# A change to a kernel

A Trainium2 kernel in raw Bass. Each change is traced through the code before it is run; then its result is given, and at the end why.

## The inputs

From the reference program:

~~~python
kernel_name = 'mk_decoder_postln_d2_seqx_r8_7ba2c5'
~~~

The reference program's inputs, by name, type and shape:

~~~text
x: float32 [4, 256, 128]
ctx_512: float32 [4, 1601, 64]
L0_attn_Wq: float32 [128, 128]
L0_attn_bq: float32 [128]
L0_attn_Wk: float32 [128, 128]
L0_attn_bk: float32 [128]
L0_attn_Wv: float32 [128, 128]
L0_attn_bv: float32 [128]
L0_attn_Wo: float32 [128, 128]
L0_attn_bo: float32 [128]
L0_xattn_Wk: float32 [128, 128]
L0_xattn_bk: float32 [128]
L0_xattn_Wq: float32 [128, 128]
L0_xattn_bq: float32 [128]
L0_xattn_Wv: float32 [128, 128]
L0_xattn_bv: float32 [128]
L0_xattn_Wck: float32 [64, 128]
L0_xattn_bck: float32 [128]
L0_xattn_Wcq: float32 [128, 128]
L0_xattn_bcq: float32 [128]
L0_xattn_Wcv: float32 [64, 128]
L0_xattn_bcv: float32 [128]
L0_xattn_Wp: float32 [128, 128]
L0_xattn_bp: float32 [128]
L0_ffn_Wg: float32 [8, 128]
L0_ffn_W1: float32 [8, 256, 128]
L0_ffn_b1: float32 [8, 256]
L0_ffn_W2: float32 [8, 256, 128]
L0_ffn_b2: float32 [8, 256]
L0_ffn_W3: float32 [8, 128, 256]
L0_ffn_b3: float32 [8, 128]
L1_attn_w_in: float32 [128, 256]
L1_attn_b_in: float32 [256]
L1_attn_w_gx: float32 [8, 32, 16]
L1_attn_b_gx: float32 [128]
L1_attn_w_ga: float32 [8, 32, 16]
L1_attn_b_ga: float32 [128]
L1_attn_a_real_param: float32 [128]
L1_attn_a_imag_param: float32 [128]
L1_attn_w_out: float32 [256, 128]
L1_attn_b_out: float32 [128]
L1_xattn_Wq: float32 [128, 128]
L1_xattn_bq: float32 [128]
L1_xattn_Wk: float32 [64, 128]
L1_xattn_bk: float32 [128]
L1_xattn_Wv: float32 [64, 128]
L1_xattn_bv: float32 [128]
L1_ffn_w1_w: float32 [512, 128]
L1_ffn_w1_s: float32 [512]
L1_ffn_w2_w: float32 [512, 128]
L1_ffn_w2_s: float32 [512]
L1_ffn_h1_w: float32 [512, 512]
L1_ffn_h1_s: float32 [512]
L1_ffn_h2_w: float32 [512, 512]
L1_ffn_h2_s: float32 [512]
L1_ffn_w3_w: float32 [128, 512]
L1_ffn_w3_s: float32 [128]
~~~

## The kernel

This version passes the check below. Parts that the changes do not touch are left out, as marked.

~~~python
from contextlib import ExitStack
import numpy as np
import concourse.bass as bass
from concourse import mybir
ALU = mybir.AluOpType
ACT = mybir.ActivationFunctionType
AX = mybir.AxisListType
F32 = mybir.dt.float32
BF16 = mybir.dt.bfloat16
F32R = mybir.dt.float32r
U32 = mybir.dt.uint32
NB, TQ, C = 4, 256, 128
T = NB * TQ
H, HD = 16, 8
TK, CC = 1601, 64
# ... lines 16 to 24 left out
E, DFF = 8, 256
HID = 512
CH = 512
NCH = T // CH
# ... lines 29 to 41 left out
EXP_LN = "natural_log_exp_and_others"
# ... lines 43 to 51 left out
def decoder_program(nc, a, out):
    persistent = ExitStack()
    with persistent:
        def keep(name, shape, dt=F32):
            return persistent.enter_context(nc.sbuf_tensor(name, shape, dt))
# ... lines 57 to 59 left out
        def sems(stack, *names):
            made = [sem_owner[0].enter_context(nc.semaphore(n)) for n in names]
            if sem_owner[0] is first_sems:
                first_named.extend(made)
            return made
        X = keep("X", [C, T])
        R = keep("R", [C, T])
# ... lines 67 to 69 left out
        col = {n: biases[:, i:i + 1] for i, n in enumerate(BIAS_COLUMNS)}
# ... lines 71 to 76 left out
        def ln_parts(stack, tag, psum_c, psum_v, r_ready, apart=False, buffers=None, first=0):
            sq, lnv, rstd = buffers or [stack.enter_context(nc.sbuf_tensor(f"{tag}_{n}", [C, T], F32)) for n in ("sq", "ln", "rstd")]
            centred, squared, var_ready, lnv_ready, rstd_ready, x_ready = sems(
# ... lines 80 to 109 left out
        later = {n: keep(f"w_{n}", a[n].shape) for n in ("wg", "iota")}
        slots_scope = ExitStack()
        persistent.enter_context(slots_scope)
        def slot(name, shape, dt):
            return slots_scope.enter_context(nc.sbuf_tensor(name, shape, dt))
# ... lines 115 to 121 left out
        def held(scope, name, shape, dt=F32):
            return scope.enter_context(nc.sbuf_tensor(name, shape, dt))
# ... lines 124 to 139 left out
        with ExitStack() as st:
# ... lines 141 to 166 left out
            ld_masks, later_in, raw_in, *parts_left = (persistent.enter_context(nc.semaphore(n)) for n in (
# ... lines 168 to 234 left out
            pe_ln, pe_ln2, act_ln, act_ln2, dve_ln, x_ready = ln_parts(st, "ln1", by_chunk[:, :, 0], by_chunk[:, :, 1], g_r,
                                                                       buffers=(qsq, *ln1_buffers))
# ... lines 237 to 255 left out
            with nc.Block() as block:
                @block.sync
                def _(sp):
# ... lines 259 to 281 left out
                    def load_split(kind, m):
# ... lines 283 to 285 left out
                        for e in range(2):
                            row = 16 * g + HD * e
                            dst = ks[s][head_rows(e)] if kind == "ks" else qq[s][head_rows(e), ("qc", "qs").index(kind)]
# ... lines 289 to 451 left out
                def _(pe):
# ... lines 453 to 639 left out
                    def half(h):
# ... lines 641 to 694 left out
                    def keep_clock(count):
                        constant = masks_b[:].rearrange("p i h n -> p (i h n)")
                        for i in range(count):
                            pe.matmul(ps[:, 0, :], constant[:, 0:128], constant[:, 0:512], start=True, stop=True)
# ... lines 699 to 723 left out
                def _(act):
# ... lines 725 to 731 left out
                    for c in range(NCH):
                        for i, (dst, bias) in enumerate(((qt, "bq0"), (kt, "bk0"))):
                            act.wait_ge(g_qk, 2 * c + i + 1)
                            act.activation(dst[:, c * CH:(c + 1) * CH], ps[:, 4 + 2 * c + i, :], ACT.Identity,
                                           bias=col[bias]).then_inc(g_qk_sb, 1)
                    def high(j):
# ... lines 738 to 743 left out
                        else:
                            act.activation(parts_of(j)[0], ps[:, j % 2, 0:w], ACT.Identity,
                                           bias=col[x_bias[kind]]).then_inc(j_hi, 1)
# ... lines 747 to 819 left out
                def _(dve):
# ... lines 821 to 827 left out
                    def own_values(c):
                        dve.wait_ge(g_v, c + 1)
                        dve.tensor_tensor(v0[:, 4 * c:4 * c + 4, 0:C], ps[:, 2 + c, :].rearrange("p (t n) -> p t n", t=4),
                                          bv0.unsqueeze(1).to_broadcast([128, 4, C]), ALU.add).then_inc(g_v_sb, 1)
# ... lines 832 to 834 left out
                    def rest(j):
# ... lines 836 to 844 left out
                        else:
                            dve.scalar_tensor_tensor(out=rem[:, j % 2, 0:w], in0=ps[:, j % 2, 0:w], scalar=col[x_bias[kind]],
                                                     in1=high, op0=ALU.add, op1=ALU.subtract).then_inc(j_rem, 1)
# ... lines 848 to 851 left out
                    def values(n):
                        dve.wait_ge(v_ps, n + 1)
                        if values_order[n][0] == "x":
                            b = values_order[n][1]
                            dve.tensor_tensor(vss[:, b], ps[:, 2 + n % 2, 0:2 * H * VW].rearrange(
                                "p (t g n) -> p g t n", t=2, g=NG), bv_x.rearrange("p (g n) -> p g n", g=NG).unsqueeze(
                                    2).to_broadcast([128, NG, 2, 4 * VW]), ALU.add).then_inc(v_sb, 1)
# ... lines 859 to 863 left out
                    def divide(b):
# ... lines 865 to 868 left out
                        dve.tensor_tensor(o_tok[:, 2 * b:2 * b + 2, :], o[:, :, 0:C],
                                          rden[:, 2 * b:2 * b + 2].unsqueeze(2).to_broadcast([128, 2, C]),
                                          ALU.mult).then_inc(g_otok, 1)
                    def residual(c):
                        dve.wait_ge(g_wo, c + 1)
                        dve.scalar_tensor_tensor(out=R[:, c * CH:(c + 1) * CH], in0=ps[:, 5 + 2 * c, :],
                                                 scalar=col["bo0"], in1=X[:, c * CH:(c + 1) * CH],
                                                 op0=ALU.add, op1=ALU.add).then_inc(g_r, 1)
# ... lines 877 to 910 left out
                    def reduce_half(m, i):
# ... lines 912 to 914 left out
                        if i < 12:
                            jt, c = i // 3, i % 3
                            dve.tensor_reduce(pm[:, m % 2, c, :, jt], banks, AX.X, ALU.max).then_inc(s1_read, 1)
                        elif i == 12:
                            dve.tensor_reduce(pm[:, m % 2, 3, :, :], banks[:, :, 0:4 * KLAST].rearrange("p e (i n) -> p e i n", i=4),
                                              AX.X, ALU.max).then_inc(s1_read, 1)
                        else:
                            t = i - 13
                            w = 128 * (t + 1)
                            dve.tensor_reduce(nm[:, :, 1, :].rearrange("p e (j t) -> p e j t", t=2)[:, :, :, t],
                                              banks[:, :, 0:2 * w].rearrange("p e (j n) -> p e j n", j=2),
                                              AX.X, ALU.max, negate=True).then_inc(s1_read, 1)
# ... lines 927 to 943 left out
                    def projected(c):
                        at = slice(c * CH, (c + 1) * CH)
                        dve.wait_ge(proj, c + 1)
                        dve.scalar_tensor_tensor(out=R[:, at], in0=ps[:, 4 + c, :], scalar=col["bp"], in1=X[:, at],
                                                 op0=ALU.add, op1=ALU.add).then_inc(b3_r, 1)
                    def last_normalise(n):
# ... lines 950 to 953 left out
                        dve.tensor_tensor(o, o, last_bc, ALU.mult).then_inc(last_scaled, 1)
                        dve.wait_ge(last_scaled, 2 * i + 2)
                        dve.tensor_tensor(o[:, 0:TQ], o[:, 0:TQ], o[:, TQ:2 * TQ], ALU.add).then_inc(last_ys, 1)
# ... lines 957 to 976 left out
        def right(name, shape, dt=F32):
            return persistent.enter_context(nc.sbuf_tensor(name, shape, dt, side="right"))
# ... lines 979 to 981 left out
        up_in, down_in = ([persistent.enter_context(nc.semaphore(f"{n}_in{s}")) for s in range(2)] for n in ("up", "down"))
        sem_owner[0] = persistent
        emit_rest(nc, a, out, keep, sems, first_sems, first_named, ln_parts, X, R, ctx_t, col, (outputs_scope, slots_scope), later,
                  (up_w, down_w, exp_bias, up_in, down_in, exp_scr), b3, comb_scr, ctx_scr)
def emit_rest(nc, a, out, keep, sems, first_sems, first_named, ln_parts, X, R, ctx_t, col, scopes, later, experts, b3,
# ... lines 987 to 995 left out
        for part in range(2):
            src = parts_of_all[part, bass.ds(e, 1), :, 2 * DFF:].rearrange("o p n -> (o p) n")
            sp.dma_start(down_w[s][part][:].bitcast(F32), src).then_inc(down_in[s], 16)
    for scope in scopes:
# ... lines 1000 to 1008 stand in the diff
            return st.enter_context(nc.sbuf_tensor(name, shape, dt))
        wg, ident, iota = (later[n] for n in ("wg", "ident", "iota"))
        top = sb("top", [128, 8, 8])
        idx = sb("idx", [128, 8, 8], U32)
        idxf = sb("idxf", [128, 8, 8])
        w12 = sb("w12", [128, 8, 4])
        w2 = sb("w2", [128, 8, 1])
        c1 = sb("c1", [128, 8, E])
        c2 = sb("c2", [128, 8, E])
        comb = sb("comb", [128, 8, E])
        comb_t = sb("comb_t", [E, T])
        NF = DFF // 128
        comb_bc = [sb(f"comb_bc{s}", [128, T]) for s in range(2)]
        sg = sb("sg", [128, 2, CH])
        hv = sb("hv", [128, 2, CH])
        whole = sb("whole4", [128, 4, CH])
        hh = [sb(f"hh_{part}", [128, 4, CH], F32R) for part in ("high", "low")]
        xa = [sb(f"x4_{part}", [C, T], F32R) for part in ("high", "low")]
        ln_buffers = [sb(f"ln_{n}", [C, T]) for n in ("sq", "ln", "rstd")]
        ps = st.enter_context(nc.psum_tensor("ps4", [128, 8, 512], F32))
        (r_kept, gates, chain, expd, combs, comb_ps, comb_sb, first_ps, stored) = sems(
            st, "r_kept", "gates", "b3_chain", "expd", "combs", "comb_ps", "comb_sb", "first_ps", "stored")
        comb_in = sems(st, "comb_in0", "comb_in1")
        (x_high, x_low, full_done, high_done, later_in, gv_ready, sg_done, hv_done, h_done, w3_done, out_done, r_ready) = sems(
            st, "b4_x_high", "b4_x_low", "b4_full", "b4_high", "b4_later", "gv_ready", "sg_done", "hv_done", "h_done", "w3_done", "moe_out", "b4_r")
# ... lines 1034 to 1044 stand in the diff
                for s in range(2):
                    load_up(sp, s, s)
                    load_down(sp, s, s)
                def load_comb(e, s):
                    sp.dma_start(comb_bc[s][:], comb_scr[bass.ds(e, 1), :].to_broadcast([128, T])).then_inc(comb_in[s], 16)
# ... lines 1050 to 1053 left out
                with sp.Fori(1, E // 2) as i:
                    for s in range(2):
                        sp.wait_ge(gv_ready, i * (2 * NT) + (s - 1) * NT)
                        sp.wait_ge(full_done, i * (2 * NT) + (s - 1) * NT)
                        load_up(sp, i * 2 + s, s)
                        load_comb(i * 2 + s, s)
                        sp.wait_ge(w3_done, i * (2 * NT) + (H_FREE + (s - 1) * NT))
                        load_down(sp, i * 2 + s, s)
            @block.gpsimd
            def _(pool):
# ... lines 1064 to 1067 left out
                for n in LATER:
                    pool.dma_start(later[n][:], a[n]).then_inc(later_in, 16)
                pool.dma_start(ctx_2[:].bitcast(F32), ctx_scr.rearrange("part p b n -> (part p) b n")).then_inc(later_in, 16)
                for n, weight in in_context.items():
                    pool.dma_start(weight, a[n]).then_inc(later_in, 16)
                pool.wait_ge(later_in, 16 * (len(LATER) + 1 + len(in_context)))
            @block.tensor
            def _(pe):
                pe.sem_inc(w3_done, H_FREE)
                def route(c):
                    for t in range(4 * c, 4 * c + 4):
                        last = pe.matmul(GATES[:, t, :], X[:, t * 128:(t + 1) * 128], wg[:], start=True, stop=True)
                    last.then_inc(gates, 1)
# ... lines 1081 to 1083 left out
                def weights():
                    pe.wait_ge(combs, 1)
                    for c in range(NCH):
# ... lines 1087 to 1089 left out
                        last.then_inc(first_ps, 1)
# ... lines 1091 to 1094 left out
                def biases():
                    for c in range(NCH):
                        pe.wait_ge(comb_sb, c + 1)
                        pe.matmul(ps[:, 4 + c, :], b3[:], comb_t[:, c * CH:(c + 1) * CH], start=True, stop=False,
                                  skip_group_check=True)
                def passes(o, weight, x, start):
                    pe.matmul(o, weight[0], x[0], start=start, stop=False, skip_group_check=True)
# ... lines 1102 to 1108 stand in the diff
                    for m in range(2):
                        at = m * DFF + f * 128
                        last = passes(ps[:, 2 * m + k % 2, :], [w[:, at:at + 128] for w in up_w[s]],
# ... lines 1112 to 1118 stand in the diff
                    passes(ps[:, 4 + c, :], [w[:, f * 128:(f + 1) * 128] for w in down_w[s]], [h[:, k, :] for h in hh],
                           False).then_inc(w3_done, 1)
                def expert(i, s, before):
                    pe.wait_ge(up_in[s], i * 48 + 48)
                    for k in range(NT):
                        if before is None and k < NCH:
                            if k == 1:
                                pe.wait_ge(x2_ready, 1)
                                route(1)
                            pe.wait_ge(x_high, k + 1)
                            pe.wait_ge(x_low, k + 1)
                        up(i, s, k)
                        if before is None and k == NCH - 1:
                            weights()
                        if before is None and k == NT - 1:
                            biases()
                        if k == NT - 1:
                            down(i, s, 0)
                        elif before:
# ... lines 1138 to 1153 stand in the diff
                def x_part(c):
                    at = slice(c * CH, (c + 1) * CH)
                    act.activation(xa[0][:, at], X[:, at], ACT.Copy).then_inc(x_high, 1)
                x_part(0)
                act_ln2_c(1)
                act_ln2_v(1)
                act.wait_ge(x2_ready, 1)
                x_part(1)
                act.wait_ge(chain, DIFFERENCE)
# ... lines 1163 to 1169 stand in the diff
                                   bias=exp_bias[s][:, f:f + 1]).then_inc(sg_done, 1)
# ... lines 1171 to 1177 stand in the diff
                        gate(i, s, k)
                        if first and k == 1:
                            for c in range(NCH):
# ... lines 1181 to 1197 stand in the diff
                dve.sem_inc(hv_done, GV_FREE)
                def x_part(c):
                    at = slice(c * CH, (c + 1) * CH)
                    dve.wait_ge(x_high, c + 1)
                    dve.tensor_tensor(xa[1][:, at], X[:, at], xa[0][:, at], ALU.subtract).then_inc(x_low, 1)
# ... lines 1203 to 1205 left out
                def link(ins):
                    count[0] += 1
                    ins.then_inc(chain, 1)
                def linked(back=0):
                    dve.wait_ge(chain, count[0] - back)
                dve.wait_ge(gates, 2)
# ... lines 1212 to 1221 left out
                dve.wait_ge(expd, 1)
                link(dve.tensor_scalar(w12[:, :, 2:3], w12[:, :, 1:2], 1.0, None, ALU.add))
                linked(1)
                link(dve.tensor_tensor(c1[:], iota[:].rearrange("p (t e) -> p t e", t=8),
                                       idxf[:, :, 0:1].to_broadcast([128, 8, E]), ALU.is_equal))
                linked(1)
                link(dve.reciprocal(w12[:, :, 3:4], w12[:, :, 2:3]))
                link(dve.tensor_tensor(c2[:], iota[:].rearrange("p (t e) -> p t e", t=8),
                                       idxf[:, :, 1:2].to_broadcast([128, 8, E]), ALU.is_equal))
                linked(1)
                link(dve.tensor_tensor(w2[:], w12[:, :, 1:2], w12[:, :, 3:4], ALU.mult))
                link(dve.tensor_tensor(c1[:], c1[:], w12[:, :, 3:4].to_broadcast([128, 8, E]), ALU.mult))
                linked(1)
                link(dve.tensor_tensor(c2[:], c2[:], w2[:].to_broadcast([128, 8, E]), ALU.mult))
# ... lines 1236 to 1252 stand in the diff
                                      ALU.mult).then_inc(full_done, 1)
                def low_part(i, s, k):
                    dve.wait_ge(high_done, i * (2 * NT) + (s * NT + k + 1))
                    dve.tensor_tensor(hh[1][:, k, :], whole[:, k, :], hh[0][:, k, :],
                                      ALU.subtract).then_inc(h_done, 1)
# ... lines 1258 to 1260 left out
                for c in range(NCH):
# ... lines 1262 to 1264 left out
                for k in range(2):
                    scaled(0, 0, k)
                low_part(0, 0, 0)
                for k in range(2, NT):
# ... lines 1269 to 1290 stand in the diff
    with ExitStack() as st:
        def sb(name, shape, dt=F32):
# ... lines 1293 to 1302 stand in the diff
        total = sb("total6", [128, 2, 2, TQ])
        shift = sb("shift6", [128, 2, TQ])
        osb = sb("osb6", [128, 2, TQ])
        high_w, low_w = ({n: sb(f"{part}_{n}", a[n].shape, F32R) for n in FFN_WEIGHTS} for part in ("high", "low"))
        with ExitStack() as whole_scope:
            ffn_w = {n: whole_scope.enter_context(nc.sbuf_tensor(f"w_{n}", a[n].shape, F32))[:] for n in ("w12", "w3")}
        hidden_parts = [sb(f"hidden{i}", [128, NM, CH], F32R) for i in range(3)]
        ln_buffers = [sb(f"ln456_{n}", [C, T]) for n in ("sq", "ln", "rstd")]
# ... lines 1311 to 1322 stand in the diff
                                                                           buffers=ln_buffers)
        wq = later["wq6"]
        wk = later["wk6"]
        ones = later["ones6"]
        ctx_k = later["ctx_k"]
        wv, ident = later["wv6"], later["ident"]
        qk_high, qk_low = qk[:, 0, :], qk[:, 1, :]
        bkq = sb("bkq6", [128, 2 * NB])
        nm = sb("nm6", [128, 2 * NB])
        nm_b = sb("nm_b6", [128, 2 * NB])
        rden, att = (later["carry"][:, i * 2 * TQ:(i + 1) * 2 * TQ].rearrange("p (s q) -> p s q", s=2) for i in range(2))
        (q_ps, q_sb, qk_ps, qk_sb, s1_ready, s1_red, row_ps, row_sb, s2_ready, exp_done, av_done, o_sb, fin_ps,
         drec, added, att_done, r_ready, split, ffn_in, bkq_sb, nm_done, filled, qk_part, weight_high, bkq_ps) = sems(st, *[f"b6_{n}" for n in (
             "q_ps", "q_sb", "qk_ps", "qk_sb", "s1_ready", "s1_red", "row_ps", "row_sb", "s2_ready", "exp_done",
             "av_done", "o_sb", "fin_ps", "drec", "added", "att_done", "r", "split", "ffn_in", "bkq_sb", "nm_done", "filled", "qk_part", "weight_high", "bkq_ps")])
        pe_ln5, pe_ln5_v, act_ln5, act_ln5_v, dve_ln5, x5_ready = ln_parts(st, "ln5", s1[:, 0:2, :], s1[:, 2:4, :], r_ready,
                                                                   buffers=ln_buffers)
# ... lines 1340 to 1359 left out
        (x_split, full_done, high_done, g1_done, g2_done, up_ps, sg_done, ha_done, h1_ps, hb_done, h2_ps, hc_done, y_ps, r7_ready, stored) = sems(
            st, *[f"b7_{n}" for n in ("x_split", "full_done", "high_done", "g1_done", "g2_done", "up_ps", "sg_done", "ha_done", "h1_ps", "hb_done", "h2_ps", "hc_done", "y_ps",
                                      "r", "stored")])
        pe_ln, pe_ln2, act_ln, _, dve_ln, x_ready, act_log, act_exp = ln_parts(
            st, "ln6", ps[:, 4:6, :], ps[:, 6:8, :], r7_ready, apart=True, buffers=ln_buffers)
        tiles = [(c, m) for c in range(NCH) for m in range(NM)]
        with nc.Block() as block:
            @block.sync
            def _(sp):
                for c in range(NCH):
                    sp.wait_ge(x_ready, c + 1)
                    sp.dma_start(out[:, c * CH:(c + 1) * CH], X[:, c * CH:(c + 1) * CH]).then_inc(stored, 16)
                sp.wait_ge(stored, 16 * NCH)
            @block.gpsimd
            def _(pool):
                pool.wait_ge(states_ps, NCH)
                for n in ffn_w:
                    pool.dma_start(ffn_w[n], a[n]).then_inc(ffn_in, 16)
                pool.wait_ge(ffn_in, 16 * len(ffn_w))
                for k, (c, m) in enumerate(tiles):
                    pool.wait_ge(high_done, k + 1)
                    pool.tensor_tensor(ha[c][1][:, m, :], whole[:, k % 4, :], ha[c][0][:, m, :],
# ... lines 1382 to 1399 stand in the diff
                        pe.matmul(ps[:, 7, 0:3 * C], wgate[:, 0, 0, :], wgate_row, start=True, stop=True)
                pe.matmul(ps[:, 0, 0:C], later["wq6_t"][:], wk[:], start=True, stop=True)
                pe.matmul(ps[:, 0, C:C + 1], wk[:], col["bq6"], start=True, stop=True).then_inc(qk_w_ps, 1)
                def state_products(c, parts):
                    for i in parts:
                        pe.wait_ge(chain[c], PRODUCTS + i + 3)
                        last = pe.matmul(ps[:, 4 + c, :], wout[:, i // 2, :], v[("t1", "t2", "t5", "t6")[i]][:, c * CH:(c + 1) * CH],
                                         start=(i == 0), stop=(i == 3))
                        if i == 3:
                            last.then_inc(states_ps, 1)
                def query_products(c, bank):
                    pe.wait_ge(x4_ready, c + 1)
                    pe.matmul(ps[:, bank, :], qk_w[:, 0:C], X[:, c * CH:(c + 1) * CH], start=True, stop=True).then_inc(qk_ps, 1)
# ... lines 1413 to 1418 left out
                def queries(c, bank):
                    pe.matmul(ps[:, bank, :], wq[:], X[:, c * CH:(c + 1) * CH], start=True, stop=True).then_inc(q_ps, 1)
                def query_major(b, t):
                    n = 2 * b + t
                    if t == 0:
                        pe.wait_ge(qk_sb, 1 + b // (NB // NCH))
# ... lines 1425 to 1432 left out
                def max_row(b):
# ... lines 1434 to 1436 left out
                    if b == 1:
                        pe.wait_ge(bkq_sb, NCH)
# ... lines 1439 to 1456 left out
                def outputs(b, p):
                    k = b * PAIRS + p
                    pe.wait_ge(exp_done, k + 1)
                    for t in range(2 * p, min(2 * p + 2, NKT)):
                        m = 128 if t < NKT - 1 else KLAST
                        side = slice(CC * (t % 2), CC * (t % 2 + 1))
# ... lines 1463 to 1480 left out
                        done = passes(ps[:, UP[k % len(UP)][i], :], (high_w["w12"][:, i, :], low_w["w12"][:, i, :]), m,
                                      [part[c][:] for part in xa], True, True)
                    done.then_inc(up_ps, 1)
                pe.wait_ge(gate_sb, 2 * NCH)
# ... lines 1485 to 1507 stand in the diff
                for b in range(NB):
                    for p in range(PAIRS):
                        if p + 1 < PAIRS:
                            scores_t(b, p + 1)
# ... lines 1512 to 1517 left out
                        if b == 0 and p == 3:
                            pe.wait_ge(qk_sb, NCH)
# ... lines 1520 to 1563 left out
                for c in range(NCH):
# ... lines 1565 to 1567 left out
                                      [part[:, i, :] for part in hc[c]], i == 0, i == NM - 1)
                    done.then_inc(y_ps, 1)
                pe_ln(0)
                pe_ln(1)
                pe_ln2(0)
# ... lines 1573 to 1596 stand in the diff
                    act.activation(v["nrm"][:, s], v["ga"][:, s], ACT.Exp, scale=sp_[:, 6:7]).then_inc(mags, 1)
                    act.activation(v["mag"][:, s], v["ga"][:, s], ACT.Exp, scale=sp_[:, 5:6]).then_inc(mags, 1)
                for c in range(NCH):
                    s = slice(c * CH, (c + 1) * CH)
                    act.wait_ge(nrm_in, 2 * c + 2)
                    act.activation(v["nrm"][:, s], v["nrm"][:, s], ACT.Sqrt).then_inc(nrm_out, 1)
                act.preload_act_table(ACT.Sin)
                for c in range(NCH):
                    s = slice(c * CH, (c + 1) * CH)
# ... lines 1606 to 1616 stand in the diff
                act.activation(qk_w[:], ps[:, 0, 0:C + 1], ACT.Copy).then_inc(qk_w_sb, 1)
                act_ln4(0)
                act_ln4_v(0)
                def queries(c, bank):
                    act.wait_ge(q_ps, c + 1)
                    act.activation(q[:, c * CH:(c + 1) * CH], ps[:, bank, :], ACT.Identity, bias=col["bq6"]).then_inc(q_sb, 1)
# ... lines 1623 to 1627 left out
                def shifts(k):
# ... lines 1629 to 1631 left out
                    if k < 2:
                        act.wait_ge(*((qk_sb, 1), (r4_ready, NCH))[k])
# ... lines 1634 to 1639 left out
                for b in range(NB):
                    for p in range(PAIRS):
# ... lines 1642 to 1648 left out
                        act.activation(prob[0:m, k % RING].rearrange("p i q -> p (i q)")[:, 0:w], s2[0:m, k % 2, 0:w],
                                       ACT.Exp).then_inc(exp_done, 1)
# ... lines 1651 to 1668 left out
                for k, (c, m) in enumerate(tiles):
# ... lines 1670 to 1672 left out
                    act.activation(sg[:, k % 2, :], ps[:, UP[k % len(UP)][0], :], ACT.Silu, scale=col[f"s1_{m}"]).then_inc(sg_done, 1)
# ... lines 1674 to 1679 left out
                def gelus(scale, banks, ready, done, read, read_before):
                    for k, (c, m) in enumerate(tiles):
# ... lines 1682 to 1686 left out
                        act.activation(whole[:, k % 4, :], ps[:, banks[k % 2], :], ACT.Gelu,
                                       scale=col[f"{scale}_{m}"]).then_inc(done, 1)
# ... lines 1689 to 1692 left out
                act.preload_act_table_set("natural_log")
                act_ln(0)
                act_ln(1)
                act_log(0)
                act_log(1)
                act.preload_act_table_set(EXP_LN)
                act_exp(0)
# ... lines 1700 to 1712 stand in the diff
                    count[c] += 1
                def last_step(c):
                    dve.wait_ge(chain[c], count[c])
                def before_last(c):
# ... lines 1717 to 1723 stand in the diff
                    last_step(c)
                    step(c, dve.tensor_tensor(w["t1"], w["tau"], w["tk"], ALU.subtract))
                    last_step(c)
                    step(c, dve.tensor_scalar(w["thi"], w["t1"], ROUND12, ROUND12, ALU.add, ALU.subtract))
                    last_step(c)
                    step(c, dve.tensor_tensor(w["tlo"], w["t1"], w["thi"], ALU.subtract))
                    before_last(c)
                    step(c, dve.tensor_tensor_scan(w["chi"], w["carry"], w["thi"], 0.0, ALU.mult, ALU.add))
                    before_last(c)
                    step(c, dve.tensor_tensor_scan(w["clo"], w["carry"], w["tlo"], 0.0, ALU.mult, ALU.add))
                    before_last(c)
                    step(c, dve.tensor_scalar(w["tk"], w["chi"], ROUND, ROUND, ALU.add, ALU.subtract))
# ... lines 1736 to 1738 left out
                    step(c, dve.tensor_tensor(w["tau"], w["t1"], w["clo"], ALU.add))
                    assert count[c] == THETA
                def norms(c):
                    w = by_chunk[c]
                    dve.wait_ge(mags, 2 * c + 2)
                    dve.memset(w["mag"][:, ::TQ], 0.0)
                    dve.tensor_scalar(w["t2"], w["nrm"], -1.0, 1.0, ALU.mult, ALU.add).then_inc(nrm_in, 1)
                    dve.wait_ge(nrm_in, 2 * c + 1)
                    dve.tensor_scalar(w["nrm"], w["t2"], 1e-6, None, ALU.max).then_inc(nrm_in, 1)
                def inputs(c):
                    w = by_chunk[c]
                    dve.wait_ge(nrm_out, c + 1)
                    step(c, dve.tensor_tensor(w["gx"], w["nrm"], w["gx"], ALU.mult))
                    last_step(c)
                    step(c, dve.tensor_tensor(w["xre"], w["xre"], w["gx"], ALU.mult))
                    step(c, dve.tensor_tensor(w["xim"], w["xim"], w["gx"], ALU.mult))
                    assert count[c] == INPUTS
                def states(c):
                    w = by_chunk[c]
                    dve.wait_ge(trig, 3 * c + 3)
                    step(c, dve.scalar_tensor_tensor(out=w["sn"], in0=w["s"], scalar=2.0, in1=w["c"], op0=ALU.mult, op1=ALU.mult))
# ... lines 1760 to 1775 left out
                    dve.tensor_tensor_scan(w["xre"], w["mag"], w["t1"], 0.0, ALU.mult, ALU.add).then_inc(chain[c], 1)
# ... lines 1777 to 1779 left out
                    dve.tensor_tensor_scan(w["xim"], w["mag"], w["t3"], 0.0, ALU.mult, ALU.add).then_inc(chain[c], 1)
# ... lines 1781 to 1793 left out
                def output(c):
                    dve.wait_ge(states_ps, c + 1)
                    dve.scalar_tensor_tensor(out=R[:, c * CH:(c + 1) * CH], in0=ps[:, 4 + c, :], scalar=col["b_out"],
                                             in1=X[:, c * CH:(c + 1) * CH], op0=ALU.add, op1=ALU.add).then_inc(r4_ready, 1)
                def split_x(c):
                    at = slice(c * CH, (c + 1) * CH)
                    dve.wait_ge(x5_ready, c + 1)
                    dve.tensor_copy(xa[0][c][:], X[:, at]).then_inc(x_split, 1)
                    dve.wait_ge(x_split, 2 * c + 1)
                    dve.tensor_tensor(xa[1][c][:], X[:, at], xa[0][c][:], ALU.subtract).then_inc(x_split, 1)
                def split_qk(c, bank):
                    at = slice(c * CH, (c + 1) * CH)
                    dve.wait_ge(qk_ps, c + 1)
                    dve.tensor_scalar(qk_high[:, at], ps[:, bank, :], qk_w[:, C:C + 1], None, ALU.add).then_inc(qk_part, 1)
                    dve.wait_ge(qk_part, c + 1)
                    dve.scalar_tensor_tensor(out=qk_low[:, at], in0=ps[:, bank, :], scalar=qk_w[:, C:C + 1], in1=qk_high[:, at],
                                             op0=ALU.add, op1=ALU.subtract).then_inc(qk_sb, 1)
                def add(b, p):
                    k = b * PAIRS + p
                    dve.wait_ge(exp_done, k + 1)
                    if p == 1:
                        if b >= 2:
                            dve.wait_ge(fin_ps, b - 1)
                        dve.tensor_tensor(total[:, b % 2], prob[:, (k - 1) % RING], prob[:, k % RING], ALU.add).then_inc(added, 1)
                    elif p:
                        dve.wait_ge(added, (PAIRS - 1) * b + p - 1)
                        rows, sides = (slice(0, 128), slice(0, 2)) if p < PAIRS - 1 else (slice(0, KLAST), slice(0, 1))
                        dve.tensor_tensor(total[rows, b % 2, sides], total[rows, b % 2, sides], prob[rows, k % RING, sides],
                                          ALU.add).then_inc(added, 1)
# ... lines 1823 to 1825 left out
                def maxima(b, tiles):
# ... lines 1827 to 1833 left out
                    if t:
                        dve.wait_ge(bkq_sb, 1 + b // (NB // NCH))
# ... lines 1836 to 1859 left out
                for b in range(NB):
# ... lines 1861 to 1882 left out
                    dve.tensor_tensor(att[:, b % 2, :], fin[:, 0:TQ], rden[:, b % 2, :], ALU.mult).then_inc(att_done, 1)
# ... lines 1884 to 1887 left out
                    if b % 2:
                        last.then_inc(r_ready, 1)
# ... lines 1890 to 1921 left out
LATER = ("win", "wgate", "wout", "carry", "wq6", "wq6_t", "wk6", "wv6", "ones6", "ctx_k")
FFN_WEIGHTS = ("w12", "h1w", "h2w", "w3")
BIAS_COLUMNS = ("bq0", "bk0", "bo0", "bks", "bqs", "bqc", "bp", "eps", "a_real", "one", "b_in0", "b_in1", "bgx", "bga",
                "half_pi", "a_imag", "b_out", "bq6", "bk6", "bv6", *[f"{n}_{m}" for n in ("s1", "s2", "sh1", "sh2") for m in range(4)], "s3")
def laid_out(i):
# ... lines 1927 to 1945 left out
    def value_bias(name):
        bias = value_columns(f[name][None])
# ... lines 1948 to 1976 left out
    gates = np.zeros((2, 2 * C, C), f4)
# ... lines 1978 to 2017 left out
~~~

## The check

Each version is built for the chip and then run in the instruction-level simulator with its race detector on. The run must end, and the outputs must be finite and agree with the reference within bounds. A version can fail by a data race, a semaphore race, a deadlock, NaN or inf, wrong values, a read of memory that it has not written, or a refusal by the build. The simulator fills memory that was never written with NaN and refuses most reads of bytes that still belong to an earlier tile. The race detector takes semaphore waits and drains, with what follows from them, as order. Queue order serves between TensorE's matmuls and transposes, except in the row-tile case below; on another engine it does not order a compute instruction's write after an earlier compute instruction's read, whatever the distance. It also counts as data races, when nothing orders them, two engines on one PSUM bank and 32-partition quadrant, reads included; two matmuls from different row tiles of one tiling mode into one bank and quadrant; and two Pool instructions in which different Q7 cores both read or both write the same 16 partitions, the cores being counted from each operand's start partition. A wait on an engine's compute instruction covers its earlier compute instructions. Most reads of SBUF or PSUM bytes last written under another tensor's name are refused, padding included.

## Change 1, to the kernel above

~~~diff
--- before.py
+++ after.py
@@ -1000,9 +1000,12 @@
         scope.close()
     later.update({n: keep(f"w_{n}", a[n].shape) for n in LATER})
     ctx_2 = keep("ctx_2", [2 * CC, NB, TKE], F32R)
+    sp_ = keep("sp_", [C, 8])
     NM = HID // 128
     def over_context(tensor, n, dt):
         return tensor[:].bitcast(dt).rearrange("p b k -> p (b k)")[:, n * NM * CH:(n + 1) * NM * CH].rearrange("p (m n) -> p m n", m=NM)
+    x_scope = ExitStack()
+    x_first = {n: x_scope.enter_context(nc.sbuf_tensor(f"r_{n}", [C, T], F32)) for n in ("xre", "xim")}
     in_context = {n: over_context(ctx_t, 1 + i, F32) for i, n in enumerate(("h1w", "h2w"))}
     with ExitStack() as st:
         def sb(name, shape, dt=F32):
@@ -1034,11 +1037,14 @@
         pe_ln2_c, pe_ln2_v, act_ln2_c, act_ln2_v, dve_ln2, x2_ready = ln_parts(
             st, "ln2", ps[:, 4:6, :], ps[:, 6:8, :], r_kept, buffers=ln_buffers, first=1)
         pe_ln, pe_ln2, act_ln, act_ln2, dve_ln, x_ready = ln_parts(
-            st, "ln3", ps[:, 0:2, :], ps[:, 2:4, :], r_ready, buffers=ln_buffers)
+            st, "ln3", ps[:, 6:8, :], ps[:, 4:6, :], r_ready, buffers=ln_buffers)
         GV_FREE, H_FREE = 2, 4
         GATES, FIRST, TURNED = ps[:, 6, 0:8 * E].rearrange("p (t e) -> p t e", t=8), ps[:, 6:8, :], ps[0:E, 4:6, :]
         tiles = [(f, c) for f in range(NF) for c in range(NCH)]
+        chunk_tiles = [(f, c) for c in range(NCH) for f in range(NF)]
         NT = len(tiles)
+        def tile(i, s, k):
+            return (chunk_tiles if isinstance(i, int) and i == E // 2 - 1 and s == 1 else tiles)[k]
         with nc.Block() as block:
             @block.sync
             def _(sp):
@@ -1102,7 +1108,7 @@
                     pe.matmul(o, weight[0], x[1], start=False, stop=False, skip_group_check=True)
                     return pe.matmul(o, weight[1], x[0], start=False, stop=True, skip_group_check=True)
                 def up(i, s, k):
-                    f, c = tiles[k]
+                    f, c = tile(i, s, k)
                     done = i * (2 * NT) + (s * NT + k + 1)
                     pe.wait_ge(sg_done, done)
                     pe.wait_ge(hv_done, done)
@@ -1112,7 +1118,7 @@
                                       [x[:, c * CH:(c + 1) * CH] for x in xa], True)
                     last.then_inc(gv_ready, 1)
                 def down(i, s, k):
-                    f, c = tiles[k]
+                    f, c = tile(i, s, k)
                     pe.wait_ge(h_done, i * (2 * NT) + (s * NT + k + 1))
                     if k == 0:
                         pe.wait_ge(down_in[s], i * 32 + 32)
@@ -1138,16 +1144,23 @@
                             down(*before, k + 1)
                 expert(0, 0, None)
                 expert(0, 1, (0, 0))
-                with pe.Fori(1, E // 2) as i:
+                with pe.Fori(1, E // 2 - 1) as i:
                     expert(i, 0, (i - 1, 1))
                     expert(i, 1, (i, 0))
-                for k in range(1, NT):
-                    down(E // 2 - 1, 1, k)
-                pe.wait_ge(r_ready, 2)
+                last = E // 2 - 1
+                expert(last, 0, (last - 1, 1))
+                expert(last, 1, (last, 0))
+                for k in range(1, NT - 1):
+                    down(last, 1, k)
                 pe_ln(0)
+                down(last, 1, NT - 1)
+                pe_ln2(0)
                 pe_ln(1)
-                pe_ln2(0)
                 pe_ln2(1)
+                pe.wait_ge(later_in, 16 * (len(LATER) + 1 + len(in_context)))
+                pe.wait_ge(x_ready, 1)
+                for i in range(2):
+                    pe.matmul(ps[:, i, :], later["win"][:, i, :], X[:, 0:CH], start=True, stop=True).then_inc(first_ps, 1)
             @block.scalar
             def _(act):
                 act.sem_inc(sg_done, GV_FREE)
@@ -1163,7 +1176,7 @@
                 act.activation(w12[:, :, 1:2], w12[:, :, 0:1], ACT.Exp).then_inc(expd, 1)
                 act.preload_act_table(ACT.Silu)
                 def gate(i, s, k):
-                    f = tiles[k][0]
+                    f = tile(i, s, k)[0]
                     act.wait_ge(gv_ready, i * (2 * NT) + (s * NT + k + 1))
                     act.wait_ge(hv_done, i * (2 * NT) + (s * NT + k + 1))
                     act.activation(sg[:, k % 2, :], ps[:, k % 2, :], ACT.Silu,
@@ -1171,7 +1184,7 @@
                 def high_part(i, s, k):
                     act.wait_ge(full_done, i * (2 * NT) + (s * NT + k + 1))
                     act.activation(hh[0][:, k, :], whole[:, k, :], ACT.Copy).then_inc(high_done, 1)
-                def expert(i, s, first=False):
+                def expert(i, s, first=False, last=False):
                     act.wait_ge(up_in[s], i * 48 + 48)
                     gate(i, s, 0)
                     for k in range(1, NT):
@@ -1181,17 +1194,28 @@
                                 act.wait_ge(first_ps, c + 1)
                                 act.activation(comb_bc[0][:, c * CH:(c + 1) * CH], FIRST[:, c, :], ACT.Copy).then_inc(comb_in[0], 8)
                         high_part(i, s, k - 1)
+                    if last:
+                        act.preload_act_table_set(EXP_LN)
                     high_part(i, s, NT - 1)
                 expert(0, 0, True)
                 expert(0, 1)
-                with act.Fori(1, E // 2) as i:
+                with act.Fori(1, E // 2 - 1) as i:
                     for s in range(2):
                         expert(i, s)
-                act.preload_act_table_set(EXP_LN)
+                for s in range(2):
+                    expert(E // 2 - 1, s, last=s == 1)
+                act.activation(sp_[:, 0:1], col["a_real"], ACT.Abs).then_inc(expd, 1)
+                act.wait_ge(expd, 2)
+                act.activation(sp_[:, 1:2], sp_[:, 0:1], ACT.Exp, scale=-1.0).then_inc(expd, 1)
+                act.wait_ge(expd, 3)
+                act.activation(sp_[:, 2:3], sp_[:, 1:2], ACT.Ln, bias=col["one"]).then_inc(expd, 1)
                 act_ln(0)
+                act_ln2(0)
                 act_ln(1)
-                act_ln2(0)
                 act_ln2(1)
+                for i, (n, b) in enumerate((("xre", "b_in0"), ("xim", "b_in1"))):
+                    act.wait_ge(first_ps, NCH + i + 1)
+                    act.activation(x_first[n][:, 0:CH], ps[:, i, :], ACT.Identity, bias=col[b])
             @block.vector
             def _(dve):
                 dve.sem_inc(r_kept, NCH)
@@ -1236,17 +1260,17 @@
                 linked()
                 dve.tensor_tensor(comb[:], c1[:], c2[:], ALU.add).then_inc(combs, 1)
                 def weighted(i, s, k):
-                    f, c = tiles[k]
+                    f, c = tile(i, s, k)
                     gated(i, s, k)
                     scaled(i, s, k)
                 def gated(i, s, k):
-                    f, c = tiles[k]
+                    f, c = tile(i, s, k)
                     dve.wait_ge(sg_done, i * (2 * NT) + (GV_FREE + s * NT + k + 1))
                     dve.scalar_tensor_tensor(out=hv[:, k % 2, :], in0=ps[:, 2 + k % 2, :],
                                              scalar=exp_bias[s][:, NF + f:NF + f + 1],
                                              in1=sg[:, k % 2, :], op0=ALU.add, op1=ALU.mult).then_inc(hv_done, 1)
                 def scaled(i, s, k):
-                    f, c = tiles[k]
+                    f, c = tile(i, s, k)
                     dve.wait_ge(hv_done, i * (2 * NT) + (GV_FREE + s * NT + k + 1))
                     dve.wait_ge(w3_done, i * (2 * NT) + (s * NT + k + 1))
                     dve.tensor_tensor(whole[:, k, :], hv[:, k % 2, :], comb_bc[s][:, c * CH:(c + 1) * CH],
@@ -1269,22 +1293,34 @@
                     weighted(0, 0, k)
                     low_part(0, 0, k - 1)
                 low_part(0, 0, NT - 1)
-                def expert(i, s):
+                def expert(i, s, last=False):
                     dve.wait_ge(comb_in[s], i * 16 + 16)
                     dve.wait_ge(up_in[s], i * 48 + 48)
                     weighted(i, s, 0)
                     for k in range(1, NT):
                         weighted(i, s, k)
                         low_part(i, s, k - 1)
+                    if last:
+                        residual(0)
                     low_part(i, s, NT - 1)
+                def residual(c):
+                    dve.wait_ge(w3_done, H_FREE + (E - 1) * NT + NF * (c + 1))
+                    dve.tensor_tensor(R[:, c * CH:(c + 1) * CH], ps[:, 4 + c, :], X[:, c * CH:(c + 1) * CH],
+                                      ALU.add).then_inc(r_ready, 1)
                 expert(0, 1)
-                with dve.Fori(1, E // 2) as i:
+                with dve.Fori(1, E // 2 - 1) as i:
                     for s in range(2):
                         expert(i, s)
-                dve.wait_ge(w3_done, H_FREE + E * NT)
-                for c in range(NCH):
-                    dve.tensor_tensor(R[:, c * CH:(c + 1) * CH], ps[:, 4 + c, :], X[:, c * CH:(c + 1) * CH],
-                                      ALU.add).then_inc(r_ready, 1)
+                for s in range(2):
+                    expert(E // 2 - 1, s, last=s == 1)
+                residual(1)
+                dve.wait_ge(expd, 4)
+                link(dve.tensor_scalar(sp_[:, 3:4], col["a_real"], 0.0, None, ALU.max))
+                linked()
+                link(dve.tensor_tensor(sp_[:, 4:5], sp_[:, 3:4], sp_[:, 2:3], ALU.add))
+                linked()
+                dve.tensor_scalar(sp_[:, 5:6], sp_[:, 4:5], -8.0, None, ALU.mult)
+                dve.tensor_scalar(sp_[:, 6:7], sp_[:, 4:5], -16.0, None, ALU.mult)
                 dve_ln(0)
                 dve_ln(1)
     first_sems.close()
@@ -1293,10 +1329,11 @@
             return st.enter_context(nc.sbuf_tensor(name, shape, dt))
         RING = 4
         win, wgate, wout, carry = (later[n] for n in ("win", "wgate", "wout", "carry"))
-        names = ("tau", "tk", "chi", "clo", "gx", "ga", "nrm", "xre", "xim", "mag", "thi", "tlo", "s", "c", "sn", "cs",
+        names = ("tau", "tk", "chi", "clo", "gx", "ga", "nrm", "mag", "thi", "tlo", "s", "c", "sn", "cs",
                  "t1", "t2", "t3", "t4")
         with ExitStack() as states_scope:
-            v = {n: states_scope.enter_context(nc.sbuf_tensor(f"r_{n}", [C, T], F32)) for n in names}
+            v = {**x_first, **{n: states_scope.enter_context(nc.sbuf_tensor(f"r_{n}", [C, T], F32)) for n in names}}
+        x_scope.close()
         prob = sb("prob6", [128, RING, 2, TQ])
         qk = sb("qk6", [2 * CC, 2, T], F32R)
         q = sb("q6", [C, T])
@@ -1311,12 +1348,12 @@
         v.update(t5=v["thi"], t6=v["tlo"], sq=v["ga"], carry=carry)
         by_chunk = [{n: t[:, c * CH:(c + 1) * CH] for n, t in v.items()} for c in range(NCH)]
         THETA, INPUTS, PRODUCTS = 10, 13, 20
-        sp_ = sb("sp_", [C, 8])
+        GATE_ORDER, GATE_AT = (1, 0), (2, 6)
         qk_w = sb("qk_w", [C, C + 1])
         ps = st.enter_context(nc.psum_tensor("ps5", [128, 8, 512], F32))
         s1, s2, o_ps, fin = ps[:, 0:4, :], ps[:, 4:6, :], ps[:, 6, :], ps[:, 7, :]
-        (xh, xh_sb, gate_ps, gate_sb, spc, spe, spd, mags, nrm_in, nrm_out, trig, states_ps, r4_ready, act_chain, qk_w_ps, qk_w_sb) = sems(
-            st, "xh", "xh_sb", "gate_ps", "gate_sb", "spc", "spe", "spd", "mags", "nrm_in", "nrm_out", "trig", "states_ps", "b5_r",
+        (xh, xh_sb, gate_ps, gate_sb, mags, nrm_in, nrm_out, trig, states_ps, r4_ready, act_chain, qk_w_ps, qk_w_sb) = sems(
+            st, "xh", "xh_sb", "gate_ps", "gate_sb", "mags", "nrm_in", "nrm_out", "trig", "states_ps", "b5_r",
             "b5_act", "qk_w_ps", "qk_w_sb")
         chain = sems(st, "b5_chain0", "b5_chain1")
         pe_ln4, pe_ln4_v, act_ln4, act_ln4_v, dve_ln4, x4_ready = ln_parts(st, "ln4", ps[:, 6:8, :], ps[:, 0:2, :], r4_ready,
@@ -1382,18 +1419,18 @@
                                        ALU.subtract).then_inc(ha_done, 1)
             @block.tensor
             def _(pe):
-                for c in range(NCH):
-                    for i in range(2):
-                        pe.matmul(ps[:, 2 * c + i, :], win[:, i, :], X[:, c * CH:(c + 1) * CH],
-                                  start=True, stop=True).then_inc(xh, 1)
-                for c in range(NCH):
-                    pe.wait_ge(xh_sb, 2 * c + 2)
-                    for i in range(2):
+                def gate_products(c):
+                    for i in GATE_ORDER:
                         for half, x in enumerate(("xre", "xim")):
                             side = slice(64 * half, 64 * (half + 1))
-                            last = pe.matmul(ps[side, 4 + 2 * c + i, :], wgate[:, i, half, side], v[x][:, c * CH:(c + 1) * CH],
+                            last = pe.matmul(ps[side, GATE_AT[c] + i, :], wgate[:, i, half, side], v[x][:, c * CH:(c + 1) * CH],
                                              start=True, stop=True)
                         last.then_inc(gate_ps, 1)
+                gate_products(0)
+                for i in range(2):
+                    pe.matmul(ps[:, 4 + i, :], win[:, i, :], X[:, CH:2 * CH], start=True, stop=True).then_inc(xh, 1)
+                pe.wait_ge(xh_sb, 2)
+                gate_products(1)
                 wgate_row = wgate[:].rearrange("p i h n -> p (i h n)")[:, 0:3 * C]
                 def keep_clock(count):
                     for i in range(count):
@@ -1485,23 +1522,22 @@
                 pe.wait_ge(chain[0], INPUTS + 1)
                 keep_clock(8)
                 state_products(0, range(4))
-                keep_clock(2)
+                keep_clock(1)
                 pe_ln4(0)
-                keep_clock(2)
+                keep_clock(1)
                 pe_ln4_v(0)
-                keep_clock(6)
+                keep_clock(3)
                 pe.wait_ge(qk_w_sb, 1)
                 query_products(0, 4)
                 queries(0, 5)
-                keep_clock(1)
                 query_major(0, 0)
                 bias_products(0, 6)
-                keep_clock(6)
+                keep_clock(1)
                 query_major(0, 1)
-                state_products(1, range(3))
-                keep_clock(2)
+                state_products(1, range(2))
+                keep_clock(1)
                 max_row(0)
-                state_products(1, (3,))
+                state_products(1, (2, 3))
                 pe.wait_ge(row_sb, 1)
                 scores_t(0, 0)
                 pe_ln4(1)
@@ -1573,24 +1609,19 @@
                 pe_ln2(1)
             @block.scalar
             def _(act):
+                act.preload_act_table(ACT.Sigmoid)
+                def gates(c):
+                    for n, i in enumerate(GATE_ORDER):
+                        dst, b = (("gx", "bgx"), ("ga", "bga"))[i]
+                        act.wait_ge(gate_ps, 2 * c + n + 1)
+                        act.activation(v[dst][:, c * CH:(c + 1) * CH], ps[:, GATE_AT[c] + i, :], ACT.Sigmoid,
+                                       bias=col[b]).then_inc(gate_sb, 1)
+                gates(0)
+                for i, (dst, b) in enumerate((("xre", "b_in0"), ("xim", "b_in1"))):
+                    act.wait_ge(xh, i + 1)
+                    act.activation(v[dst][:, CH:2 * CH], ps[:, 4 + i, :], ACT.Identity, bias=col[b]).then_inc(xh_sb, 1)
+                gates(1)
                 act.preload_act_table_set(EXP_LN)
-                act.activation(sp_[:, 0:1], col["a_real"], ACT.Abs).then_inc(act_chain, 1)
-                act.wait_ge(act_chain, 1)
-                act.activation(sp_[:, 1:2], sp_[:, 0:1], ACT.Exp, scale=-1.0).then_inc(act_chain, 1)
-                act.wait_ge(act_chain, 2)
-                act.activation(sp_[:, 2:3], sp_[:, 1:2], ACT.Ln, bias=col["one"]).then_inc(spc, 1)
-                for c in range(NCH):
-                    for i, (dst, b) in enumerate((("xre", "b_in0"), ("xim", "b_in1"))):
-                        act.wait_ge(xh, 2 * c + i + 1)
-                        act.activation(v[dst][:, c * CH:(c + 1) * CH], ps[:, 2 * c + i, :], ACT.Identity,
-                                       bias=col[b]).then_inc(xh_sb, 1)
-                for c in range(NCH):
-                    for i, (dst, b) in enumerate((("gx", "bgx"), ("ga", "bga"))):
-                        act.wait_ge(gate_ps, 2 * c + i + 1)
-                        act.activation(v[dst][:, c * CH:(c + 1) * CH], ps[:, 4 + 2 * c + i, :], ACT.Sigmoid,
-                                       bias=col[b]).then_inc(gate_sb, 1)
-                act.preload_act_table_set(EXP_LN)
-                act.wait_ge(spd, 1)
                 for c in range(NCH):
                     s = slice(c * CH, (c + 1) * CH)
                     act.wait_ge(gate_sb, 2 * c + 2)
@@ -1606,11 +1637,11 @@
                     act.wait_ge(chain[c], THETA)
                     act.activation(v["tk"][:, s], v["tau"][:, s], ACT.Abs).then_inc(act_chain, 1)
                     act.activation(v["s"][:, s], v["tau"][:, s], ACT.Sin, scale=PI).then_inc(trig, 1)
-                    act.wait_ge(act_chain, 2 * c + 3)
+                    act.wait_ge(act_chain, 2 * c + 1)
                     act.activation(v["c"][:, s], v["tk"][:, s], ACT.Sin, scale=-PI, bias=col["half_pi"]).then_inc(trig, 1)
                     act.wait_ge(trig, 3 * c + 1)
                     act.activation(v["sq"][:, s], v["s"][:, s], ACT.Square).then_inc(act_chain, 1)
-                    act.wait_ge(act_chain, 2 * c + 4)
+                    act.wait_ge(act_chain, 2 * c + 2)
                     act.activation(v["cs"][:, s], v["sq"][:, s], ACT.Identity, scale=-2.0, bias=col["one"]).then_inc(trig, 1)
                 act.preload_act_table_set(EXP_LN)
                 act.wait_ge(qk_w_ps, 1)
@@ -1700,13 +1731,6 @@
                 act_exp(1)
             @block.vector
             def _(dve):
-                dve.wait_ge(spc, 1)
-                dve.tensor_scalar(sp_[:, 3:4], col["a_real"], 0.0, None, ALU.max).then_inc(spe, 1)
-                dve.wait_ge(spe, 1)
-                dve.tensor_tensor(sp_[:, 4:5], sp_[:, 3:4], sp_[:, 2:3], ALU.add).then_inc(spe, 1)
-                dve.wait_ge(spe, 2)
-                dve.tensor_scalar(sp_[:, 5:6], sp_[:, 4:5], -8.0, None, ALU.mult)
-                dve.tensor_scalar(sp_[:, 6:7], sp_[:, 4:5], -16.0, None, ALU.mult).then_inc(spd, 1)
                 count = [0] * NCH
                 def step(c, ins):
                     ins.then_inc(chain[c], 1)
@@ -1717,7 +1741,7 @@
                     dve.wait_ge(chain[c], count[c] - 1)
                 def phases(c):
                     w = by_chunk[c]
-                    dve.wait_ge(gate_sb, 2 * c + 2)
+                    dve.wait_ge(gate_sb, 2 * c + 1)
                     step(c, dve.tensor_scalar(w["tau"], w["ga"], col["a_imag"], 1.0 / (2.0 * PI), ALU.mult, ALU.mult))
                     last_step(c)
                     step(c, dve.tensor_scalar(w["tk"], w["tau"], ROUND, ROUND, ALU.add, ALU.subtract))
~~~

### Trace

1. The hunks, in order.
- H1: `sp_` becomes persistent; `x_first` (`r_xre`, `r_xim`, [128,1024] fp32) is opened in `x_scope` before the expert block.
- H2: ln3 banks become centre 6:8, variance 4:6; `tile()` gives chunk-major order for i=3, s=1.
- H3/H4: `up` and `down` use `tile`.
- H5: PE peels i=3, interleaves ln3 with the last `down`, adds two `win` matmuls into banks 0,1 that increment `first_ps`.
- H6/H7: ACT uses `tile`, peels i=3, takes the softplus chain on `expd`, reorders ln3, copies banks 0,1 to `x_first[n][:, 0:CH]`.
- H8/H9: DVE uses `tile`, gains `residual(c)`, takes the `sp_[:, 3:7]` steps.
- H10/H11: states block uses `x_first`, closes `x_scope`, drops `spc`, `spe`, `spd`; `GATE_ORDER=(1,0)`, `GATE_AT=(2,6)`.
- H12/H13: PE gate order, banks and `keep_clock` counts.
- H14 to H17: ACT gates, `act_chain` thresholds minus 2, DVE prologue removed, `gate_sb` wait `2c+1`.

2. Counts. NF=2, NCH=2, NT=4, E=8. `chunk_tiles` = (0,0),(1,0),(0,1),(1,1). `w3_done` starts at 4; seven experts bring it to 32; the last expert's downs give 33, 34 (bank 4), 35, 36 (bank 5). `residual(0)` waits 4+28+2=34, `residual(1)` waits 36, equal to the old `H_FREE + E*NT`=36. Both thresholds name the last write of their bank. `down(3,1,2)` writes bank 5 while DVE reads bank 4, a different bank. Inside `Fori`, `i` and `i-1` are register expressions and s=1 with i=3 is reached only by Python ints, so all three engines switch order on the same expert. `Fori(1,3)` runs i=1,2.

3. Can the tail deadlock? PE: `up(3,1,3)`, `down 0`, `down 1` (`h_done` 30), `down 2` (31), `pe_ln(0)`, `down 3` (32). DVE: `weighted 3`, `low_part 2` (`h_done` 31), `residual(0)` needs `w3_done` 34, which needs only `h_done` 30; then `low_part 3` needs `high_done` 32, which ACT gives before `act_ln(0)`. `pe_ln(0)` needs `r_ready` 1, given by `residual(0)`. `pe_ln2(1)` needs `act_ln(1)`, which follows `act_ln2(0)`, fed by `pe_ln2(0)`. `x_ready` 1 comes from `dve_ln(0)`, after `expd` 4, given before `act_ln(0)`. No cycle appears.

4. ln3 banks. The bodies of `ln_parts` are left out, including whether `pe_ln(c)` waits `r_ready`; `r_ready` is passed in as the readiness semaphore. Centre bank 6+c: last readers are ACT's `FIRST` copies at expert 0, earlier on ACT than every `sg_done` that PE later waits on, so covered. Variance bank 4: last reader is `residual(0)`, whose increment is `r_ready` 1, needed by `pe_ln(0)` before `pe_ln2(0)`. Bank 5: `pe_ln2(1)` follows `pe_ln(1)`, which needs `r_ready` 2. `pe_ln2(0)` writes bank 4 while `residual(1)` reads bank 5: disjoint. Its start flag clears bank 4 only, and that sum has been consumed.

5. New `win` matmuls into banks 0,1. Last readers are `gate(3,1,2)` and `gate(3,1,3)` on ACT. `down 3` waits `h_done` 32, which follows `high_done` 32, an ACT instruction after both gates; the order holds. `win` is loaded under `later_in`, and the wait is the full count of all those DMAs, the same value Pool waits for. `X[:, 0:CH]` is guarded by `x_ready` 1; `dve_ln(1)` writes the other half. `first_ps` stands at 2 after `weights()`, so the new increments give 3, 4, matching `NCH+i+1`. All come from PE in program order.

6. `expd` and `sp_`. ACT alone increments: 1 (router), 2 (Abs), 3 (Exp), 4 (Ln). DVE's `wait_ge(expd, 1)` is ordered before increment 2: DVE passes it before its expert work, and ACT's later waits on `hv_done` follow from that. Each ACT read-after-write has its wait. On DVE `linked()` guards columns 3 and 4; columns 5 and 6 are written unsignalled and read only in the next block. `link` uses `count[0]` as a Python count; no linked instruction is printed inside the loop, so the threshold stays true. `EXP_LN` is preloaded after the last Silu and holds both Exp and Ln; Copy and Abs are filler in every set by the Trainium skill, "ScalarE: Activation LUTs".

7. Reads across the block boundary. `gate_products(0)` reads `xre`, `xim` chunk 0 with no wait, and ACT reads `sp_[:, 5:7]` with no wait. The passing code already reads `X`, written by `dve_ln` in the previous block, as its first PE instruction without a wait, so the block end has to order the blocks; the new reads rest on that same edge. The objects in `v` are the `x_first` tensors themselves, so the name written is the name read.

8. Allocation. `x_scope` opens before the expert `st`, which closes first; in the states block `st` has taken no SBUF tensor before `x_scope.close()` once `states_scope` exits, so frees stay nested. The layout is unchanged in the states block except that `xre`, `xim` sit first and `sp_` lies below. Tensors `prob` (8192 B), `qk` (8192 B), `q` and later ones alias the state buffers. `prob` now covers exactly `xre`+`xim` rather than `tau`+`tk`; `qk` covers `tau`,`tk`; `q` covers `chi`. Does an alias get written before the state code is done? `qk_high[:, 0:CH]` lies on `tau` chunk 0, `qk_low[:, 0:CH]` on `tk` chunk 0; chunk 1 halves are untouched until chunk 1. ACT's reads of `tau`/`tk` are covered by `trig`. `q[:, 0:CH]` lies on `chi` chunk 0, finished at `THETA`. `prob` slot 0 covers `xre[:, 0:512]`, slot 1 `xre` chunk 1, slots 2,3 `xim`. The first Exp follows `scores_t(0,0)`, issued after `state_products(1,(2,3))`, which waits `chain[1]` at 26, the last product of chunk 1, so DVE's reads of `xre`/`xim` precede it. Whether `states` uses `tk` or `chi` is left out of the print. The expert block grows by 8224 B; its total cannot be formed.

9. States block banks and semaphores. Chunk 0 gates use banks 3 then 2, `win` chunk 1 banks 4,5, chunk 1 gates banks 7 then 6: all first uses. Both halves contract over all 128 rows and differ by column tile. `gate_ps` 1..4 pair with n=0 (`ga`), n=1 (`gx`), so `gate_sb` `2c+1` is `ga`, all that `phases` reads. `gx` is read in `inputs` after `nrm_out`, behind ACT's `gate_sb` `2c+2`. `inputs(0)` overwrites `xre` chunk 0 after those gates were consumed. `keep_clock` on bank 7 follows `gate_sb` 4. `state_products` on banks 4,5 follow ACT's copies, which `xh_sb` 2 covers. The `qk_w` matmuls use bank 0, which nothing in this block uses before them. `act_chain` loses two increments, matching `2c+1`, `2c+2`. `max_row(0)` moves one product earlier; its body is left out and waits on chunk 0 data.

10. Weighing. No printed line gives an unordered access, a wrong count or a cycle. Left open are the SBUF total, the shifted aliasing in omitted lines, and `ln_parts`. The riskiest new access is `pe_ln2(0)` writing bank 4 soon after `residual(0)` reads it; the `r_ready` increment on that read, needed by `pe_ln(0)`, closes it. The version is expected to pass.

Verdict before the run: it passes the check (chance of passing: 66 in 100).

### Result

The version passed the check. It also gave the right result on a Trainium2 chip.

## Why change 1 passed

A near version read memory that it had not written, or went out of bounds:

~~~text
RuntimeError: Attempt to read data for sbuf tensor r_xre (id: 111) accessed memory that's potentially conflicting with
  - xre_first (line 1010, 
~~~

From that version to this one:

~~~diff
--- before.py
+++ after.py
@@ -1005,9 +1005,10 @@
     def over_context(tensor, n, dt):
         return tensor[:].bitcast(dt).rearrange("p b k -> p (b k)")[:, n * NM * CH:(n + 1) * NM * CH].rearrange("p (m n) -> p m n", m=NM)
+    x_scope = ExitStack()
+    x_first = {n: x_scope.enter_context(nc.sbuf_tensor(f"r_{n}", [C, T], F32)) for n in ("xre", "xim")}
     in_context = {n: over_context(ctx_t, 1 + i, F32) for i, n in enumerate(("h1w", "h2w"))}
     with ExitStack() as st:
         def sb(name, shape, dt=F32):
             return st.enter_context(nc.sbuf_tensor(name, shape, dt))
-        x_first = {n: sb(f"{n}_first", [C, T]) for n in ("xre", "xim")}
         wg, ident, iota = (later[n] for n in ("wg", "ident", "iota"))
         top = sb("top", [128, 8, 8])
@@ -1329,8 +1330,9 @@
         RING = 4
         win, wgate, wout, carry = (later[n] for n in ("win", "wgate", "wout", "carry"))
-        names = ("xre", "xim", "tau", "tk", "chi", "clo", "gx", "ga", "nrm", "mag", "thi", "tlo", "s", "c", "sn", "cs",
+        names = ("tau", "tk", "chi", "clo", "gx", "ga", "nrm", "mag", "thi", "tlo", "s", "c", "sn", "cs",
                  "t1", "t2", "t3", "t4")
         with ExitStack() as states_scope:
-            v = {n: states_scope.enter_context(nc.sbuf_tensor(f"r_{n}", [C, T], F32)) for n in names}
+            v = {**x_first, **{n: states_scope.enter_context(nc.sbuf_tensor(f"r_{n}", [C, T], F32)) for n in names}}
+        x_scope.close()
         prob = sb("prob6", [128, RING, 2, TQ])
         qk = sb("qk6", [2 * CC, 2, T], F32R)
~~~

The change was most exposed at the hand-over of `xre` and `xim` chunk 0. ACT now writes `x_first[n][:, 0:CH]` at the end of the expert block, and `gate_products(0)` reads `v[x][:, 0:CH]` in the states block, where nothing rewrites that half first. Before the change, ACT wrote both chunks under `r_xre` and `r_xim` inside the states block, ahead of the `xh_sb` wait.

The deciding rule comes from the check and the message, not from a skill page: most reads of bytes last written under another tensor's name are refused. The near version wrote into `sb(f"{n}_first", [C, T])`, freed with the expert block's `st`. It then allocated a new `r_xre` as the first of `names`, over the same bytes. The message names that pair: a read of `r_xre` conflicting with `xre_first`. The reader is likely the first matmul of `gate_products(0)`; the message does not name it.

This version allocates `r_xre` and `r_xim` in `x_scope`, which outlives the expert block. `v = {**x_first, ...}` reuses those tensors, so writer and reader share one name. `x_scope.close()` then frees the space for the attention buffers.

Whether the near version's bytes would have lined up on a chip: not run. This version's result on the chip was right.

The trace in hindsight. Two details named here are false, and neither changes the verdict. Step 1 numbers 17 hunks where the diff has 18: the ACT changes take three hunks, H6 to H8, so every later number is one too low. Step 4 says the `FIRST` copies precede every `sg_done` that PE later waits on, but `up(0, 0, 2)` and `up(0, 0, 3)` wait for 3 and 4, given by `gate(0, 0, 0)` and `gate(0, 0, 1)` ahead of those copies; the waits from the next expert on do cover them. Step 7 decided it: "the name written is the name read". The counts recount correctly: `w3_done` 34 and 36, `h_done` 30, 31, 32, `first_ps` 3 and 4, `chain[1]` 26, and 8224 B. Steps 3, 4 and 10 rested on the left-out `ln_parts` waiting on `r_ready`, step 7 on unprinted block-end ordering, step 8 on an assumed allocator layout and the omitted `states` lines, and step 9 on the omitted `max_row`. The pass settles the SBUF total, the ln3 bank reuse and the shifted aliasing. Step 10 ranked `pe_ln2(0)` on bank 4 as riskiest; the near version broke at the hand-over.

To carry over. When a write moves into an earlier block than its reader, check that the reader uses the same tensor object and that its scope stays open across both blocks. Most reads through a fresh allocation over the same bytes, before they are written under the new name, are refused by the check.
